# A change to a kernel

A Trainium2 kernel in raw Bass. Each change is traced through the code before it is run; then its result is given, and at the end why.

## The inputs

The reference program's inputs, by name, type and shape:

~~~text
x: float32 [6250, 64]
src: int32 [200000]
dst: int32 [200000]
edge_attr_64: float32 [200000, 64]
L0_gnn_Wl1: float32 [64, 64]
L0_gnn_bl1: float32 [64]
L0_gnn_Wr1: float32 [64, 64]
L0_gnn_br1: float32 [64]
L0_gnn_We1: float32 [64, 64]
L0_gnn_att1: float32 [64]
L0_gnn_bo1: float32 [64]
L0_gnn_Wl2: float32 [64, 64]
L0_gnn_bl2: float32 [64]
L0_gnn_Wr2: float32 [64, 64]
L0_gnn_br2: float32 [64]
L0_gnn_We2: float32 [64, 64]
L0_gnn_att2: float32 [64]
L0_gnn_bo2: float32 [64]
L0_gnn_Wskip: float32 [64, 64]
L0_gnn_bskip: float32 [64]
L1_gnn_eps: float32 []
L1_gnn_W1: float32 [64, 64]
L1_gnn_b1: float32 [64]
L1_gnn_W2: float32 [64, 64]
L1_gnn_b2: float32 [64]
L1_gnn_gamma: float32 [64]
L1_gnn_beta: float32 [64]
L2_gnn_qk_w: float32 [64, 64]
L2_gnn_qk_b: float32 [64]
L2_gnn_v_w: float32 [64, 64]
L2_gnn_v_b: float32 [64]
L2_gnn_o_w: float32 [64, 64]
L2_gnn_o_b: float32 [64]
L2_gnn_ln_g: float32 [64]
L2_gnn_ln_b: float32 [64]
L3_gnn_W1: float32 [64, 128]
L3_gnn_b1: float32 [128]
L3_gnn_W2: float32 [128, 64]
L3_gnn_b2: float32 [64]
~~~

## The kernel

This version passes the check below. Parts that the changes do not touch are left out, as marked.

~~~python
import concourse.bass as bass
from concourse import mybir
from contextlib import ExitStack
import numpy as np
F32 = mybir.dt.float32
BF16 = mybir.dt.bfloat16
I32 = mybir.dt.int32
I16 = mybir.dt.int16
ALU = mybir.AluOpType
ACT = mybir.ActivationFunctionType
AX = mybir.AxisListType
P = 128
N = 6250
D = 64
E = 200000
NT = -(-N // P)
NP = NT * P
GE = 512
GC = GE // P
# ... lines 20 to 23 left out
TG = 4
RING = 8
# ... lines 26 to 31 left out
IDLE = HB - 1
NCH = EP // P
# ... lines 34 to 40 left out
NWC = -(-NW // P)
# ... lines 42 to 45 left out
FREE = 16
ROW = D
# ... lines 48 to 52 left out
class Kit:
    def __init__(self, nc, ctx):
        self.nc, self.ctx = nc, ctx
    def sb(self, name, shape, dt=F32, ctx=None):
        return (ctx or self.ctx).enter_context(self.nc.sbuf_tensor(name, shape, dt))
    def ps(self, name, shape, dt=F32, ctx=None):
        return (ctx or self.ctx).enter_context(self.nc.psum_tensor(name, shape, dt))
    def sem(self, name):
        self.sems.append(self.held.enter_context(self.nc.semaphore(name)))
        return self.sems[-1]
def phase(build_phase):
# ... lines 64 to 68 left out
            def _(pool):
                for sem in k.sems:
                    pool.sem_clear(sem)
# ... lines 72 to 81 left out
        def _(dve):
            dve.memset(x_sb[:], 0.0).then_inc(s_z, 1)
            dve.memset(ones[:], 1.0)
        @block.sync
        def _(sp):
            sp.wait_ge(s_z, 1)
            sp.dma_start(x_sb[:, 0:full, :], x_d[0:full * P, :].rearrange("(t p) f -> p t f", p=P)).then_inc(s_x, 16)
            sp.dma_start(x_sb[0:N - full * P, full, :], x_d[full * P:N, :]).then_inc(s_x, 16)
            sp.wait_ge(s_x, 32)
# ... lines 91 to 140 left out
        def _(act):
            act.wait_ge(s_var, 1)
            act.activation(sd[:, 0:NT], var[:, 0:NT], ACT.Sqrt).then_inc(s_sd, 1)
def tile_groups():
    return [(a, min(a + TG, NT)) for a in range(0, NT, TG)]
@phase
def linear(nc, k, tag, h, w_d, width, out, ident):
    s_w, s_one = k.sem(tag + "_w"), k.sem(tag + "_one")
    s_turned, s_ht, s_made, s_out = (k.sem(tag + x) for x in ("_turned", "_ht", "_made", "_out"))
    groups = tile_groups()
    last = len(groups) - 1
    with ExitStack() as own:
        w_sb = k.sb(tag + "_w_sb", [D + 1, width], F32, own)
        ht = k.sb(tag + "_ht_sb", [D + 1, 2, TG * P], F32, own)
        turned = [k.ps(f"{tag}_tp{j}", [P, TG * P], F32, own) for j in range(2)]
        made = [k.ps(f"{tag}_mp{j}", [P, TG, P], F32, own) for j in range(2)]
        block = own.enter_context(nc.Block())
        @block.sync
        def _(sp):
            sp.dma_start(w_sb[:], w_d).then_inc(s_w, 16)
        @block.tensor
        def _(pe):
            def turn(g):
                a, z = groups[g]
                if g >= 2:
                    pe.wait_ge(s_ht, g - 1)
                for t in range(a, z):
                    op = pe.transpose(turned[g % 2][0:D, (t - a) * P:(t - a + 1) * P], h[:, t, :], ident[:])
                op.then_inc(s_turned, 1)
            def apply(g):
                a, z = groups[g]
                pe.wait_ge(s_ht, g + 1)
                if g >= 2:
                    pe.wait_ge(s_out, g - 1)
                for t in range(a, z):
                    op = pe.matmul(made[g % 2][:, t - a, 0:width], ht[:, g % 2, (t - a) * P:(t - a + 1) * P], w_sb[:],
                                   start=True, stop=True)
                op.then_inc(s_made, 1)
            turn(0)
            pe.wait_ge(s_w, 16)
            pe.wait_ge(s_one, 1)
            for g in range(1, last + 1):
                turn(g)
                apply(g - 1)
            apply(last)
        @block.scalar
        def _(act):
            for g, (a, z) in enumerate(groups):
                act.wait_ge(s_turned, g + 1)
                if g >= 2:
                    act.wait_ge(s_made, g - 1)
                n = (z - a) * P
                act.activation(ht[0:D, g % 2, 0:n], turned[g % 2][0:D, 0:n], ACT.Copy).then_inc(s_ht, 1)
        @block.vector
        def _(dve):
            dve.memset(ht[D:D + 1, :, :], 1.0).then_inc(s_one, 1)
            for g, (a, z) in enumerate(groups):
                dve.wait_ge(s_made, g + 1)
                dve.tensor_copy(out[:, a:z, 0:width], made[g % 2][:, 0:z - a, 0:width]).then_inc(s_out, 1)
@phase
def visit_list(nc, k, dstr_d, dst16_d, code_d, turns_sb, scr_d, ident):
    s_in, s_pad, s_16, s_mm, s_rt, s_bc = (k.sem("vl_" + x) for x in ("in", "pad", "i16", "minmax", "round", "bcast"))
    s_code, s_tr, s_c, s_out, s_io = (k.sem("vl_" + x) for x in ("code", "turned", "codei", "stored", "iota"))
    full = NG // P
    with ExitStack() as own:
        sb = lambda n, s, d=F32: k.sb("vl_" + n, s, d, own)
# ... lines 207 to 229 left out
        block = own.enter_context(nc.Block())
        @block.sync
        def _(sp):
            sp.wait_ge(s_pad, 1)
            rows = dstr_d.rearrange("(g e) -> g e", e=GE)
            sp.dma_start(dst[:, 0:full, :], rows[0:full * P, :].rearrange("(a p) e -> p a e", p=P)).then_inc(s_in, 16)
            sp.dma_start(dst[0:NG - full * P, full, :], rows[full * P:NG, :]).then_inc(s_in, 16)
# ... lines 237 to 251 left out
        def _(pool):
            pool.iota(rank[:], [[P, VCOLS]], base=0, channel_multiplier=1,
                      allow_small_or_imprecise_dtypes=True).then_inc(s_io, 1)
        @block.vector
        def _(dve):
# ... lines 257 to 326 left out
            dve.wait_ge(s_tr, 1)
# ... lines 328 to 331 left out
        def _(pe):
            pe.wait_ge(s_code, 1)
            pe.transpose(tp[:, 0, :], grp[:, 0:P], ident[:])
            pe.transpose(tp[0:VCOLS - P, 1, :], grp[:, P:VCOLS], ident[:]).then_inc(s_tr, 1)
def split3(dve, src, parts, rest):
    dve.tensor_copy(parts(0), src)
    dve.drain()
    dve.tensor_tensor(rest, src, parts(0), ALU.subtract)
    dve.drain()
    dve.tensor_copy(parts(1), rest)
    dve.drain()
    dve.tensor_tensor(rest, rest, parts(1), ALU.subtract)
    dve.drain()
    dve.tensor_copy(parts(2), rest)
    dve.drain()
class Counting:
    def __init__(self, k, ctx):
        sb = lambda n, s, d=F32: k.sb("adj_" + n, s, d, ctx)
# ... lines 350 to 357 left out
        self.tiles = sb("tiles", [P, 2, NT, WT, WD], BF16)
@phase
def adjacency_plan(nc, k, dstr_d, srcc_d, dstc_d, mm_d, wt_d, plan):
    s_in, s_mm, s_rt, s_bc, s_win, s_wt, s_tab = (k.sem("adj_" + x) for x in
                                                  ("in", "mm", "round", "bcast", "win", "wt", "tab"))
    s_cols, s_iota, s_set = k.sem("adj_cols"), k.sem("adj_iota"), k.sem("adj_set")
# ... lines 364 to 366 left out
    with ExitStack() as prep:
# ... lines 368 to 371 left out
        part = pb("part", [P, NCH], I32)
# ... lines 373 to 380 left out
        first = pb("first", [P, NWC])
        last = pb("last", [P, NWC])
        win_i = pb("win_i", [P, 2, NWC], I32)
        full = NCH // P
        block = prep.enter_context(nc.Block())
        @block.sync
        def _(sp):
            sp.wait_ge(s_set, 1)
            rows = dstr_d.rearrange("(c e) -> c e", e=P)
            sp.dma_start(dst[:, 0:full, :], rows[0:full * P, :].rearrange("(a p) e -> p a e", p=P)).then_inc(s_in, 16)
            sp.dma_start(dst[0:NCH - full * P, full, :], rows[full * P:NCH, :]).then_inc(s_in, 16)
# ... lines 392 to 405 left out
        def _(pool):
            f = dict(allow_small_or_imprecise_dtypes=True)
            pool.iota(iota_lo[:], [[1, P]], base=0, channel_multiplier=0, **f)
            pool.iota(iota_key[:], [[1, WD * NT]], base=0, channel_multiplier=0, **f)
            pool.iota(up[:], [[1, NCH]], base=1, channel_multiplier=0, **f)
            pool.iota(wlo[:], [[WD * P, NWC]], base=0, channel_multiplier=WD, **f)
            pool.iota(winbase[:], [[WD * NT, NW]], base=0, channel_multiplier=0, **f)
            pool.drain().then_inc(s_iota, 1)
        @block.vector
        def _(dve):
            dve.memset(dst[:, full, :], 0)
            dve.drain().then_inc(s_set, 1)
# ... lines 418 to 466 left out
def gat_tables(nc, k, tag, xlr, rows_d, xr_d):
    s_row, s_xr, s_out = k.sem(tag + "_rows"), k.sem(tag + "_xr"), k.sem(tag + "_rows_out")
    with ExitStack() as own:
        rows = k.sb(tag + "_rows_sb", [P, NT, ROW], F32, own)
# ... lines 471 to 473 left out
        block = own.enter_context(nc.Block())
        @block.vector
        def _(dve):
            dve.memset(none[:], 0.0)
            dve.tensor_copy(rows[:], xlr[:, :, 0:D])
            dve.drain().then_inc(s_row, 1)
            split3(dve, xlr[:, :, D:2 * D], lambda j: xr3[:, :, j, :], rest[:])
            dve.drain().then_inc(s_xr, 1)
        @block.sync
        def _(sp):
            sp.wait_ge(s_row, 1)
            sp.dma_start(rows_d.rearrange("(t p) f -> p t f", p=P), rows[:]).then_inc(s_out, 16)
            sp.dma_start(xr_d[HB:HB + 1, :, :].rearrange("b p f -> (b p) f"), none[:]).then_inc(s_out, 16)
            sp.wait_ge(s_xr, 1)
            for j in range(2):
                sp.dma_start(xr_d[0:HB, :, :].rearrange("(t b) p f -> b p t f", b=2)[j],
                             xr3[HALF * j:HALF * (j + 1), :, :, :].rearrange("p t q f -> p t (q f)")).then_inc(s_out, 16)
            sp.wait_ge(s_out, 64)
@phase
def gat_edges(nc, k, tag, ea_d, src_d, dst16_d, code_d, rows_d, xr_d, we_d, att_d, acc, top, ident,
# ... lines 494 to 496 left out
    s = {n: k.sem(f"{tag}_{n}") for n in names}
    delay = {"masked": 0, "message": 0, "fifth": 0, "relu": 1, "score": 1, "top": 2, "weight": 2, "turned": 2, "evac": 2,
             "sum": 3, "acc": 4, "topped": 3, "olded": 2}
    s_loaded = k.sem(tag + "_loaded")
    s_ld = [k.sem(f"{tag}_in{j}") for j in range(RING)]
    s_g = [k.ctx.enter_context(nc.semaphore(f"{tag}_rows{j}")) for j in range(RING)]
    s_hot = [k.sem(f"{tag}_hot_{x}") for x in ("first", "even", "odd")]
    s_used = [k.sem(f"{tag}_used_{x}") for x in ("first", "even", "odd")]
    s_window, s_empty, s_stored = (k.sem(f"{tag}_{x}") for x in ("window", "emptied", "stored"))
    w_first = second * (NW // 2)
    s_set, s_tab, s_w = k.sem(tag + "_set"), k.sem(tag + "_tab"), k.sem(tag + "_wts")
# ... lines 508 to 514 left out
    with ExitStack() as own:
        sb = lambda n, sh, d=F32: k.sb(f"{tag}_{n}", sh, d, own)
        codes = sb("codes", [1, VTAB + 2], I16)
        idx = sb("idx", [P, RING, GC], I32)
        rows = sb("rows", [P, RING, GC, D + 1])
# ... lines 520 to 536 left out
        sps = [k.ps(f"{tag}_sps{j}", [P, 512], F32, own) for j in range(2)]
# ... lines 538 to 540 left out
        block = own.enter_context(nc.Block())
        @block.sync
        def _(sp):
            sp.dma_start(codes[:, 0:VTAB], code_d.rearrange("(a b) -> a b", a=1)).then_inc(s_tab, 16)
            sp.dma_start(we[:], we_d).then_inc(s_w, 16)
            sp.dma_start(att[:], att_d).then_inc(s_w, 16)
            sp.wait_ge(s_tab, 16)
            sp.wait_ge(s_set, 3)
            group = sp.alloc_register(tag + "_group")
            pair = sp.alloc_register(tag + "_sp_pair")
            half = [sp.alloc_register(f"{tag}_half{j}") for j in range(2)]
            turns = sp.value_load(turns_sb[0:1, 0:1], min_val=1, max_val=VTAB // RING)
            with sp.Fori(0, turns) as i:
                for u in range(RING):
# ... lines 555 to 569 left out
                    sp.dma_start(idx[:, u, :], src_d[bass.ds(g, 1), :, :]).then_inc(s_ld[u], 16)
                    sp.dma_start(dstb[:, u, :], dst16_d[bass.ds(g, 1), :].to_broadcast([P, GE])).then_inc(s_ld[u], 16)
                    sp.dma_start(ea[:, u, :], ea_d[bass.ds(g, 1), :, :]).then_inc(s_ld[u], 16)
                    for j in range(2):
                        sp.dma_start(xr[HALF * j:HALF * (j + 1), u, :],
                                     xr_d[bass.ds(blocks[j], 1), :, :]).then_inc(s_ld[u], 16)
        @block.gpsimd
        def _(pool):
            turns = pool.value_load(turns_sb[0:1, 0:1], min_val=1, max_val=VTAB // RING)
            pool.wait_ge(s_set, 3)
# ... lines 580 to 590 left out
        def _(dve):
# ... lines 592 to 610 left out
            dve.wait_ge(s_w, 32)
            dve.tensor_scalar(att[:], att[:], -1.0, None, ALU.mult)
            dve.drain().then_inc(s_set, 1)
            for n in ("masked", "relu", "top", "acc", "topped", "olded"):
                dve.sem_inc(s[n], FREE)
            dve.wait_ge(s_set, 3)
# ... lines 617 to 620 left out
            pair = dve.alloc_register(tag + "_dve_pair")
# ... lines 622 to 627 left out
            def hot(slot, w):
                c = dve.snap(here, min_val=0, max_val=NCH + SPARE - 1)
                dve.tensor_scalar(plan.hot_lo[:, slot, :], plan.iota_lo[:], plan.low[:, bass.ds(c, 1)], None, ALU.is_equal)
                dve.tensor_scalar(plan.hot_key[:, slot, :], plan.iota_key[:], plan.winbase[:, bass.ds(w, 1)],
                                  plan.key[:, bass.ds(c, 1)], ALU.add, ALU.is_equal).then_inc(s_hot[slot], 1)
            def count_edges(step):
# ... lines 634 to 636 left out
                with dve.Fori(0, dve.snap(span[1], min_val=1, max_val=NCH // 2)):
                    turn = dve.snap(pair_turn, min_val=1, max_val=1 << 24)
                    for b in range(2):
                        dve.reg_add(here, here, 1)
                        dve.wait_ge(s_used[1 + b], turn)
                        hot(1 + b, w)
                    dve.reg_add(pair_turn, pair_turn, 1)
            def turn(i, woven):
                tiles = [dve.snap(r, min_val=0, max_val=IDLE) for r in carry]
                for u in range(TURN):
# ... lines 647 to 653 left out
                    node = iota_node[:, bass.ds(t, 1)]
# ... lines 655 to 658 left out
                    dve.tensor_copy(top[:, bass.ds(tb, 1)], newtop[:, (u - 3) % 2:(u - 3) % 2 + 1]).then_inc(s["topped"], 1)
# ... lines 660 to 669 left out
                    dve.tensor_copy(oldtop[:, o:o + 1], top[:, bass.ds(tm, 1)]).then_inc(s["olded"], 1)
# ... lines 671 to 691 left out
        def _(act):
            for n in ("fifth", "weight", "evac"):
                act.sem_inc(s[n], FREE)
            act.sem_inc(s_set, 1)
            act.wait_ge(s_set, 3)
# ... lines 697 to 699 left out
            def visit(step, u):
                j = (u - 2) % 2
                act.wait_ge(s["top"], count("top", step, 2))
                act.wait_ge(s["turned"], count("turned", step, 4))
# ... lines 704 to 711 left out
                act.activation(relu[:, j, :], mps[j][:, 0:GE // 2], ACT.Copy, scale=0.2).then_inc(s["fifth"], 1)
                j = (u - 2) % 2
                act.wait_ge(s["turned"], count("turned", step, 2))
                act.wait_ge(s["sum"], count("sum", step, 4))
                act.activation(wtsT[:, j, :], tps[:], ACT.Copy).then_inc(s["evac"], 1)
            def empty(step, u, slot, part):
                act.wait_ge(s_window, step + 1)
                to = plan.tiles[:, bass.ds(slot, 1), :, part, :]
                act.activation(to.rearrange("p a h d -> p (a h) d"),
                               counts[u % 2][:, 0:WD * NT].rearrange("p (d h) -> p h d", h=NT), ACT.Copy).then_inc(s_empty, 1)
            def store(step, turn, to, what):
                act.wait_ge(s_empty, step + 3)
                act.wait_ge(s_stored, turn)
                act.dma_start(to, what).then_inc(s_stored, 16)
            half = NT // 2
# ... lines 727 to 737 left out
            with act.Fori(0, half) as i:
                slot = act.snap(i & 1, min_val=0, max_val=1)
# ... lines 740 to 751 left out
            act.wait_ge(s_stored, (half + 1) * 16 + 16)
        @block.tensor
        def _(pe):
            pe.wait_ge(s_w, 32)
            for n in ("message", "score", "turned", "sum"):
                pe.sem_inc(s[n], FREE)
            pe.sem_inc(s_set, 1)
            pe.wait_ge(s_set, 3)
            turns = pe.value_load(turns_sb[0:1, 0:1], min_val=1, max_val=VTAB // RING)
            for sem in s_used:
                pe.sem_inc(sem, 1)
# ... lines 763 to 765 left out
            def count_edges(step, bank):
# ... lines 767 to 773 left out
                with pe.Fori(0, pairs):
                    turn = pe.snap(pair_turn, min_val=1, max_val=1 << 24)
                    for b in range(2):
                        pe.wait_ge(s_hot[1 + b], turn)
# ... lines 778 to 780 left out
            def turn(i, woven):
                for u in range(RING):
# ... lines 783 to 793 left out
                    for c in (0, 2, 1, 3):
                        last = pe.matmul(mps[j][64 * (c // 2):64 * (c // 2) + 64, P * (c % 2):P * (c % 2) + P],
                                         rows[:, v, c, 0:D], ident[:], start=False, stop=(c % 2 == 1))
                    last.then_inc(s["message"], 1)
# ... lines 798 to 800 left out
                    for h in range(2):
                        last = pe.matmul(sps[j][:, h * (GE // 2):(h + 1) * (GE // 2)], att[:, h, :], relu[:, j, :],
                                         start=True, stop=True)
                    last.then_inc(s["score"], 1)
# ... lines 805 to 809 left out
                    for c in range(GC):
                        last = pe.transpose(tps[:, c * P:(c + 1) * P], wts[:, j, c * P:(c + 1) * P], ident[:])
                    last.then_inc(s["turned"], 1)
# ... lines 813 to 815 left out
                    for c in range(GC):
                        last = pe.matmul(aps[:, 0:D + 1], wtsT[:, j, c * P:(c + 1) * P], rows[:, v, c, 0:D + 1],
                                         start=(c == 0), stop=(c == GC - 1))
                    last.then_inc(s["sum"], 1)
# ... lines 820 to 824 left out
def gat_merge(nc, k, tag, acc, top):
    s_diff, s_exp = k.sem(tag + "_merge_diff"), k.sem(tag + "_merge_exp")
    with ExitStack() as own:
        odd = k.sb(tag + "_odd_top", [P, NT], F32, own)
# ... lines 829 to 834 left out
        block = own.enter_context(nc.Block())
        @block.vector
        def _(dve):
# ... lines 838 to 847 left out
            dve.wait_ge(s_exp, 1)
# ... lines 849 to 855 left out
        def _(act):
            act.wait_ge(s_diff, 1)
            act.activation(fall[:], fall[:], ACT.Exp).then_inc(s_exp, 1)
def gat_mean(nc, k, acc, out, bias_sb, st, add=None):
    with nc.Block() as block:
        @block.vector
        def _(dve):
            whole = acc[:].rearrange("p (t b) f -> p t b f", b=2)[:, :, 0, :]
            dve.tensor_scalar(st[:, 0, 0:NT], whole[:, :, D], 1e-16, None, ALU.add)
            dve.drain()
            dve.reciprocal(st[:, 1, 0:NT], st[:, 0, 0:NT])
            dve.drain()
            dve.tensor_tensor(out[:], whole[:, :, 0:D], per_node(st[:, 1, :]), ALU.mult)
            dve.drain()
            dve.tensor_tensor(out[:], out[:], bias_sb[:].unsqueeze(1).to_broadcast([P, NT, D]), ALU.add)
            if add is not None:
                dve.drain()
                dve.tensor_tensor(out[:], out[:], add[:], ALU.add)
@phase
def propagate(nc, k, tag, adj_d, src, parts, out, deg, scale=None):
    HOLD = 4
    s_in = [k.sem(f"{tag}_in{j}") for j in range(HOLD)]
    s_parts, s_mm, s_st, s_out = (k.sem(tag + x) for x in ("_parts", "_mm", "_staged", "_out"))
    W = 3 * D + 1
    LEFT = NT % HOLD
    with ExitStack() as own:
# ... lines 882 to 886 left out
        block = own.enter_context(nc.Block())
        @block.sync
        def _(sp):
            def tile(t, b):
                sp.wait_ge(s_mm, t + 1)
                sp.dma_start(adj[:, b, :], adj_d[bass.ds(t, 1), :, :].rearrange("a p f -> (a p) f")).then_inc(s_in[b], 16)
            with sp.Fori(0, NT // HOLD) as i:
                for b in range(HOLD):
                    tile(i * HOLD + b, b)
            for b in range(LEFT):
                tile(NT - LEFT + b, b)
        @block.tensor
        def _(pe):
            pe.sem_inc(s_mm, HOLD)
            pe.wait_ge(s_parts, 1)
            def tile(t, turn, b):
                pe.wait_ge(s_st, t + 1)
                pe.wait_ge(s_in[b], turn * 16 + 16)
                pe.nop(nofuse=True)
                for hi in range(NT):
                    last = pe.matmul(banks[b % 2][:, 0:W], adj[:, b, hi * P:(hi + 1) * P], parts[:, hi, :],
                                     start=(hi == 0), stop=(hi == NT - 1))
                last.then_inc(s_mm, 1)
# ... lines 910 to 915 left out
        def _(act):
            act.sem_inc(s_st, 2)
            def tile(t, b):
                act.wait_ge(s_mm, t + (HOLD + 1))
                act.wait_ge(s_out, t + 1)
                act.activation(stage[:, b % 2, :], banks[b % 2][:, 0:W], ACT.Copy).then_inc(s_st, 1)
            with act.Fori(0, NT // HOLD) as i:
                for b in range(HOLD):
                    tile(i * HOLD + b, b)
            for b in range(LEFT):
                tile(NT - LEFT + b, b)
# ... lines 927 to 950 left out
def mlp(nc, k, tag, h, wa_d, hid, wb_d, bias_row, out, ident):
    s_w, s_one, s_turned, s_ht, s_first, s_hidden, s_made, s_out = (k.sem(tag + x) for x in (
        "_w", "_one", "_turned", "_ht", "_first", "_hidden", "_made", "_out"))
    kb = hid + bias_row
    groups = tile_groups()
    last = len(groups) - 1
    with ExitStack() as own:
        wa = k.sb(tag + "_wa", [D + 1, hid], F32, own)
        wb = k.sb(tag + "_wb", [kb, D], F32, own)
        ht = k.sb(tag + "_ht_sb", [D + 1, 2, TG * P], F32, own)
        h2 = k.sb(tag + "_h2_sb", [kb, 2, TG * P], F32, own)
        turned = [k.ps(f"{tag}_tp{j}", [P, TG * P], F32, own) for j in range(2)]
        hidden = [k.ps(f"{tag}_hp{j}", [P, TG * P], F32, own) for j in range(2)]
        made = [k.ps(f"{tag}_mp{j}", [P, 512], F32, own) for j in range(2)]
        block = own.enter_context(nc.Block())
        @block.sync
        def _(sp):
            sp.dma_start(wa[:], wa_d).then_inc(s_w, 16)
            sp.dma_start(wb[:], wb_d).then_inc(s_w, 16)
        @block.tensor
        def _(pe):
            def turn(g):
                a, z = groups[g]
                if g >= 2:
                    pe.wait_ge(s_ht, g - 1)
                for t in range(a, z):
                    op = pe.transpose(turned[g % 2][0:D, (t - a) * P:(t - a + 1) * P], h[:, t, :], ident[:])
                op.then_inc(s_turned, 1)
            def first(g):
                a, z = groups[g]
                n = (z - a) * P
                pe.wait_ge(s_ht, g + 1)
                if g >= 2:
                    pe.wait_ge(s_hidden, g - 1)
                pe.matmul(hidden[g % 2][0:hid, 0:n], wa[:], ht[:, g % 2, 0:n], start=True, stop=True).then_inc(s_first, 1)
# ... lines 986 to 995 left out
            pe.wait_ge(s_w, 32)
            pe.wait_ge(s_one, 1)
# ... lines 998 to 1005 left out
        def _(act):
            for g, (a, z) in enumerate(groups):
                n = (z - a) * P
                act.wait_ge(s_first, g + 1)
                if g >= 2:
                    act.wait_ge(s_made, g - 1)
                act.activation(h2[0:hid, g % 2, 0:n], hidden[g % 2][0:hid, 0:n], ACT.Relu).then_inc(s_hidden, 1)
        @block.vector
        def _(dve):
# ... lines 1015 to 1017 left out
            dve.drain().then_inc(s_one, 1)
# ... lines 1019 to 1023 left out
            for g, (a, z) in enumerate(groups):
                n = (z - a) * P
                dve.wait_ge(s_turned, g + 1)
                if g >= 2:
                    dve.wait_ge(s_first, g - 1)
                dve.tensor_copy(ht[0:D, g % 2, 0:n], turned[g % 2][0:D, 0:n]).then_inc(s_ht, 1)
# ... lines 1030 to 1034 left out
def batch_norm(nc, k, z, h, x, ones, gb_d):
    s_g, s_sq, s_mm, s_var, s_sd, s_row, s_bp = (k.sem("bn_" + n) for n in
                                                 ("gb", "sq", "sums", "var", "sd", "row", "bcast"))
    lastp = N - (NT - 1) * P
    with ExitStack() as own:
        sb = lambda n, s: k.sb("bn_" + n, s, F32, own)
# ... lines 1041 to 1048 left out
        block = own.enter_context(nc.Block())
        wide = lambda v: v.unsqueeze(1).to_broadcast([P, NT, D])
        @block.sync
        def _(sp):
            sp.dma_start(gb[:], gb_d.rearrange("(o a) b -> o a b", o=1)).then_inc(s_g, 16)
        @block.vector
        def _(dve):
# ... lines 1056 to 1058 left out
            dve.tensor_reduce(sums[:, 0, :], z[:, 0:NT - 1, :].rearrange("p t f -> p f t"), AX.X, ALU.add)
# ... lines 1060 to 1069 left out
            dve.tensor_reduce(sums[:, 1, :], sq[:, 0:NT - 1, :].rearrange("p t f -> p f t"), AX.X, ALU.add)
# ... lines 1071 to 1087 left out
            dve.tensor_tensor(z[:], z[:], wide(bc[:, 1, :]), ALU.add)
            dve.drain()
            dve.scalar_tensor_tensor(z[:], z[:], 0.0, h[:], ALU.max, ALU.add)
            dve.drain()
            dve.tensor_tensor(x[:], x[:], z[:], ALU.add)
        @block.tensor
        def _(pe):
            for j in range(2):
                pe.wait_ge(s_sq, j + 1)
                pe.matmul(tot[:, 64 * j:64 * j + D], ones[:], sums[:, j, :], start=True, stop=True).then_inc(s_mm, 1)
            pe.wait_ge(s_row, 1)
            pe.matmul(bp[:, 0:2 * D], ones[0:1, :], row[:].rearrange("o a f -> o (a f)"), start=True, stop=True).then_inc(s_bp, 1)
        @block.scalar
        def _(act):
# ... lines 1102 to 1108 stand in the diff
    PIECE = 7
    NPC = NT // PIECE
    SLOTS_IN = 4
    Q = 4
    quads = [(a, min(a + Q, NT)) for a in range(0, NT, Q)]
    NQD = len(quads)
# ... lines 1115 to 1156 stand in the diff
        sums = k.sb("at_sums", [P, GT * P], F32, own)
        dens = k.sb("at_dens", [P, GT * P], F32, own)
        den = k.sb("at_den", [P, 2, GT], F32, own)
        sps = [k.ps(f"at_s{j}", [P, 512], F32, own) for j in range(4)]
        vps = k.ps("at_v", [P, 512], F32, own)
        dps = k.ps("at_d", [P, 512], F32, own)
        fps = k.ps("at_f", [P, 512], F32, own)
        block = own.enter_context(nc.Block())
        ex_slot = lambda c: c % 4 if c < END else 4
        wt_slot = lambda c: c % 8 if c < END else 8
        folded = fps[:, 0:GT * (D + 1)].rearrange("p (a f) -> p a f", f=D + 1)
        def weights_of(g, c):
            return g * NT + (c + 1 + AHEAD)
        def quads_of(g, j):
            return g * NQD + (j + 1 + FREE)
        @block.sync
        def _(sp):
            def group(g, tiles):
                for p in range(NPC):
                    free = weights_of(g, p * PIECE - 22) if p >= 4 else weights_of(g, p * PIECE - 15 if p < 3 else -22)
                    sp.wait_ge(s_weight, free)
# ... lines 1178 to 1198 stand in the diff
                if j == 0:
                    pe.wait_ge(s_evac, g + 1)
# ... lines 1201 to 1207 stand in the diff
                    last = pe.matmul(dps[32 * h:32 * h + 32, 0:w], ones[:, 0:32], wt[:, wt_slot(c), 0:w],
                                     start=(c < 4), stop=(c + 4 >= NT))
                last.then_inc(s_quad, 1)
            def turn_back(g, tiles):
                pe.wait_ge(s_evac, g + 2)
                pe.wait_ge(s_out, g + 1)
                for a in range(tiles):
                    at = slice(a * P, a * P + P)
# ... lines 1216 to 1234 stand in the diff
        @block.scalar
        def _(act):
            act.sem_inc(s_exp, FREE)
            act.sem_inc(s_evac, 1)
            def evacuate(g, tiles):
                w = tiles * P
                act.wait_ge(s_quad, quads_of(g, NQD - 1))
                act.wait_ge(s_fold, g + 1)
                act.nop(nofuse=True)
                act.activation(sums[:, 0:w], vps[:, 0:w], ACT.Copy)
                act.activation(dens[:, 0:w], dps[:, 0:w], ACT.Copy).then_inc(s_evac, 1)
            def group(g, tiles, first=False):
                for c in range(NT):
                    w = tiles * P
                    act.wait_ge(s_score, g * NT + (c + 1))
                    act.wait_ge(s_weight, weights_of(g, c - 4 if 4 <= c < END else c - 5 if c < 4 else -1))
                    act.activation(ex[:, ex_slot(c), 0:w], sps[c % 4][:, 0:w], ACT.Exp, scale=1.0 / 8.0).then_inc(s_exp, 1)
                    if c == 7 and not first:
                        evacuate(g - 1, GT)
            group(0, GT, True)
            with act.Fori(1, GROUPS) as g:
# ... lines 1256 to 1270 stand in the diff
                    dve.wait_ge(s_in[p % SLOTS_IN], g * (16 if p == 3 else 32) + 16 * (1 + p // 4))
                dve.wait_ge(s_clip, g * NT + (c + 1))
                dve.wait_ge(s_quad, quads_of(g, c // Q - 2) if 8 <= c < END else quads_of(g, c // Q - 3) if c < 8 else quads_of(g, -1))
                view = lambda s: s.rearrange("p (a d) -> p a d", d=P)
                dve.tensor_tensor(view(wt[:, wt_slot(c), 0:tiles * P]), view(ex[:, ex_slot(c), 0:tiles * P]),
                                  adj[:, p % SLOTS_IN, 0:tiles, (c % PIECE) * P:(c % PIECE + 1) * P], ALU.mult
                                  ).then_inc(s_weight, 1)
            def finish(g, tiles):
                dve.wait_ge(s_fold, g + 2)
                dve.tensor_scalar(den[:, 0, 0:tiles], folded[:, 0:tiles, D], 1e-30, None, ALU.max)
                dve.drain()
                dve.reciprocal(den[:, 1, 0:tiles], den[:, 0, 0:tiles])
                dve.drain()
# ... lines 1284 to 1296 stand in the diff
            group(GROUPS, LAST)
            finish(GROUPS, LAST)
def add_wide(nc, k, x, y, scale=None, shift=None, relu=False):
    with nc.Block() as block:
        @block.vector
        def _(dve):
            if scale is not None:
                dve.tensor_tensor(y[:], y[:], scale[:].unsqueeze(1).to_broadcast([P, NT, D]), ALU.mult)
                dve.drain()
                dve.tensor_tensor(y[:], y[:], shift[:].unsqueeze(1).to_broadcast([P, NT, D]), ALU.add)
                dve.drain()
            dve.tensor_tensor(x[:], x[:], y[:], ALU.add)
def gin_input(nc, k, z, h, eps_sb):
    with nc.Block() as block:
        @block.vector
        def _(dve):
            dve.tensor_scalar(eps_sb[:], eps_sb[:], 1.0, None, ALU.add)
            dve.drain()
            dve.scalar_tensor_tensor(z[:], h[:], eps_sb[:, 0:1], z[:], ALU.mult, ALU.add)
@phase
def degree_scale(nc, k, deg, dinv):
    s_d, s_r = k.sem("deg_plus"), k.sem("deg_root")
    with nc.Block() as block:
        @block.vector
        def _(dve):
            dve.tensor_scalar(deg[:, 0:NT], deg[:, 0:NT], 1.0, None, ALU.add).then_inc(s_d, 1)
            dve.wait_ge(s_r, 1)
            dve.reciprocal(dinv[:, 0:NT], dinv[:, 0:NT])
        @block.scalar
        def _(act):
            act.wait_ge(s_d, 1)
            act.activation(dinv[:, 0:NT], deg[:, 0:NT], ACT.Sqrt).then_inc(s_r, 1)
def gcn_output(nc, k, z, y, dinv, bias=None, x=None):
    with nc.Block() as block:
        @block.vector
        def _(dve):
            dve.tensor_tensor(z[:], z[:], y[:], ALU.add)
            dve.drain()
            dve.tensor_tensor(z[:], z[:], per_node(dinv), ALU.mult)
            if bias is not None:
                dve.drain()
                dve.tensor_tensor(z[:], z[:], bias[:].unsqueeze(1).to_broadcast([P, NT, D]), ALU.add)
                dve.drain()
                dve.tensor_tensor(x[:], x[:], z[:], ALU.add)
STAGE = "full"
def build(nc, ins, out_d, stage):
    ctx = ExitStack()
    with ctx:
        k = Kit(nc, ctx)
        dram = lambda n, s, d: nc.dram_tensor(n, s, d).ap()
# ... lines 1347 to 1353 left out
        adj_d = dram("adj_scr", (NT, P, NT * P), BF16)
        node = lambda n, c, w=D, d=F32: k.sb(n, [P, NT, w], d, c)
        x = node("x_sb", ctx)
        h = node("h_sb", ctx)
        ident = k.sb("ident", [P, P])
        ones = k.sb("ones", [P, P])
        identb = k.sb("identb", [P, P], BF16)
# ... lines 1361 to 1367 left out
        visit_list(nc, k, ins["dst_row"], dst16_d, code_d, turns, scr_d, ident)
        def norm(tag, src, dst, **kw):
            with ExitStack() as own:
                layer_norm(nc, k, tag, src, dst, node(tag + "_tmp", own), stats, **kw)
        norm("ln0", x, h, relu_out=True)
        with ExitStack() as lay:
            plan = Counting(k, lay)
            adjacency_plan(nc, k, ins["dst_row"], ins["src_c"], ins["dst_c"], mm_d, wt_d, plan)
            g = node("g_sb", lay)
            for n in (1, 2):
                tag = f"gat{n}"
                with ExitStack() as edges:
                    with ExitStack() as own:
                        xlr = node(tag + "_xlr", own, 2 * D)
                        linear(nc, k, tag + "_lin", h if n == 1 else g, ins[f"wlr{n}"], 2 * D, xlr, ident)
# ... lines 1383 to 1385 left out
                    gat_edges(nc, k, tag, ins["ea"], ins["src_g"], dst16_d.rearrange("(g e) -> g e", e=GE), code_d,
                              rows_d, xr_d, ins[f"we{n}"], ins[f"att{n}"], acc, top, ident, iota_node, turns, plan, adj_d, n - 1)
# ... lines 1388 to 1390 left out
                    else:
                        with ExitStack() as own:
                            skip = node("skip", own)
                            linear(nc, k, "skip", h, ins["wskip"], D, skip, ident)
# ... lines 1395 to 1401 left out
        if stage == "L0":
            return store_nodes(nc, k, x, out_d)
        norm("ln1", x, h, relu_out=True)
        z = node("z_sb", ctx)
        deg = k.sb("deg", [P, NT + 1])
        dinv = k.sb("dinv", [P, NT + 1])
        with ExitStack() as own:
            parts = node("gin_parts", own, 3 * D + 1, BF16)
            propagate(nc, k, "gin_sum", adj_d, h, parts, z, deg)
        gin_input(nc, k, z, h, eps_sb)
        mlp(nc, k, "gin_mlp", z, ins["gin_w1"], D, ins["gin_w2"], 1, z, ident)
        batch_norm(nc, k, z, h, x, ones, ins["gin_gb"])
        if stage == "L1":
# ... lines 1415 to 1425 stand in the diff
            return store_nodes(nc, k, x, out_d)
        norm("ln3", x, h, relu_out=True)
        degree_scale(nc, k, deg, dinv)
        parts = node("gcn_parts", ctx, 3 * D + 1, BF16)
        propagate(nc, k, "gcn1_sum", adj_d, h, parts, z, None, scale=dinv)
        gcn_output(nc, k, z, h, dinv)
        mlp(nc, k, "gcn_mlp", z, ins["gcn_w1"], P, ins["gcn_w2"], 0, h, ident)
        propagate(nc, k, "gcn2_sum", adj_d, h, parts, z, None, scale=dinv)
        gcn_output(nc, k, z, h, dinv, vec["gcn_b2"], x)
        store_nodes(nc, k, x, out_d)
def add_pair(nc, k, out, a, h):
    with nc.Block() as block:
        @block.vector
        def _(dve):
            dve.tensor_tensor(out[:], a[:, :, 0:D], h[:], ALU.add)
@phase
def load_vectors(nc, k, ins, vec, eps_sb):
    s = k.sem("vectors_in")
    with nc.Block() as block:
        @block.sync
        def _(sp):
            for n, v in vec.items():
                sp.dma_start(v[:], ins[n].to_broadcast([P, D])).then_inc(s, 16)
            sp.dma_start(eps_sb[:], ins["eps"].to_broadcast([P, 1])).then_inc(s, 16)
            sp.wait_ge(s, 16 * (len(vec) + 1))
@phase
def store_nodes(nc, k, x, out_d):
    s = k.sem("stored")
    full = N // P
    with nc.Block() as block:
        @block.sync
        def _(sp):
            sp.dma_start(out_d[0:full * P, :].rearrange("(t p) f -> p t f", p=P), x[:, 0:full, :]).then_inc(s, 16)
            sp.dma_start(out_d[full * P:N, :], x[0:N - full * P, full, :]).then_inc(s, 16)
            sp.wait_ge(s, 32)
# ... lines 1461 to 1498 left out
def kernel(**inputs):
# ... lines 1500 to 1503 left out
    ins = {n: nc.dram_tensor(f"in_{n}", v.shape, mybir.dt.from_np(v.dtype), kind="ExternalInput").ap()
# ... lines 1505 to 1509 left out
~~~

## The check

Each version is built for the chip and then run in the instruction-level simulator with its race detector on. The run must end, and the outputs must be finite and agree with the reference within bounds. A version can fail by a data race, a semaphore race, a deadlock, NaN or inf, wrong values, a read of memory that it has not written, or a refusal by the build. The simulator fills memory that was never written with NaN and refuses most reads of bytes that still belong to an earlier tile.

## Change 1, to the kernel above

~~~diff
--- before.py
+++ after.py
@@ -1102,7 +1102,74 @@
             act.wait_ge(s_var, 1)
             act.activation(st[:, 1, :], st[:, 0, :], ACT.Sqrt).then_inc(s_sd, 1)
 @phase
-def attention(nc, k, adj_d, qkv, out, ident, identb, ones):
+def keys_and_values(nc, k, h, w_d, keys, values, ident):
+    s_w, s_one, s_turned, s_ht, s_keys, s_vals, s_kout, s_vout = (
+        k.sem("kv_" + x) for x in ("w", "one", "turned", "ht", "keys", "values", "keys_out", "values_out"))
+    groups = tile_groups()
+    last = len(groups) - 1
+    with ExitStack() as own:
+        wk = k.sb("kv_wk", [D + 1, 2, D], F32, own)
+        wv = k.sb("kv_wv", [D + 1, D], F32, own)
+        ht = k.sb("kv_ht", [D + 1, 2, TG * P], F32, own)
+        turned = [k.ps(f"kv_tp{j}", [P, TG * P], F32, own) for j in range(2)]
+        kp = [k.ps(f"kv_kp{j}", [P, TG * P], F32, own) for j in range(2)]
+        vp = [k.ps(f"kv_vp{j}", [P, 512], F32, own) for j in range(2)]
+        block = own.enter_context(nc.Block())
+        @block.sync
+        def _(sp):
+            for j in range(2):
+                sp.dma_start(wk[:, j, :], w_d[:, 0:D]).then_inc(s_w, 16)
+            sp.dma_start(wv[:], w_d[:, D:2 * D]).then_inc(s_w, 16)
+        @block.tensor
+        def _(pe):
+            def turn(g):
+                a, z = groups[g]
+                if g >= 2:
+                    pe.wait_ge(s_ht, g - 1)
+                for t in range(a, z):
+                    op = pe.transpose(turned[g % 2][0:D, (t - a) * P:(t - a + 1) * P], h[:, t, :], ident[:])
+                op.then_inc(s_turned, 1)
+            def apply(g):
+                a, z = groups[g]
+                n = (z - a) * P
+                pe.wait_ge(s_ht, g + 1)
+                if g >= 2:
+                    pe.wait_ge(s_kout, g - 1)
+                    pe.wait_ge(s_vout, g - 1)
+                    pe.nop(nofuse=True)
+                pe.matmul(kp[g % 2][:, 0:n], wk[:].rearrange("p a f -> p (a f)"), ht[:, g % 2, 0:n],
+                          start=True, stop=True).then_inc(s_keys, 1)
+                for t in range(a, z):
+                    op = pe.matmul(vp[g % 2][:, (t - a) * D:(t - a + 1) * D], ht[:, g % 2, (t - a) * P:(t - a + 1) * P],
+                                   wv[:], start=True, stop=True)
+                op.then_inc(s_vals, 1)
+            turn(0)
+            pe.wait_ge(s_w, 48)
+            pe.wait_ge(s_one, 1)
+            for g in range(1, last + 1):
+                turn(g)
+                apply(g - 1)
+            apply(last)
+        @block.scalar
+        def _(act):
+            for g, (a, z) in enumerate(groups):
+                act.wait_ge(s_turned, g + 1)
+                if g >= 2:
+                    act.wait_ge(s_vals, g - 1)
+                n = (z - a) * P
+                act.activation(ht[0:D, g % 2, 0:n], turned[g % 2][0:D, 0:n], ACT.Copy).then_inc(s_ht, 1)
+        @block.vector
+        def _(dve):
+            dve.memset(ht[D:D + 1, :, :], 1.0).then_inc(s_one, 1)
+            for g, (a, z) in enumerate(groups):
+                n = (z - a) * P
+                dve.wait_ge(s_keys, g + 1)
+                dve.tensor_copy(keys[:, a:z, :].rearrange("p t n -> p (t n)"), kp[g % 2][:, 0:n]).then_inc(s_kout, 1)
+                dve.wait_ge(s_vals, g + 1)
+                dve.tensor_copy(values[:, a:z, :].rearrange("p t f -> p (t f)"), vp[g % 2][:, 0:(z - a) * D]
+                                ).then_inc(s_vout, 1)
+@phase
+def attention(nc, k, adj_d, keys, values, out, ident, ones):
     GT = 4
     GROUPS = NT // GT
     LAST = NT - GROUPS * GT
@@ -1115,42 +1182,14 @@
     END = NT - 1
     AHEAD = 64
     LOW, HIGH = float(np.exp(-5.0)), float(np.exp(5.0))
-    s_set, s_tr, s_copied = k.sem("at_set"), [k.sem(f"at_turned{j}") for j in range(2)], [k.sem(f"at_copied{j}") for j in range(2)]
+    s_set, s_ask = k.sem("at_set"), k.sem("at_ask")
     s_in = [k.sem(f"at_in{j}") for j in range(SLOTS_IN)]
     s_score, s_exp, s_clip, s_weight, s_quad, s_evac, s_fold, s_out = (
         k.sem("at_" + n) for n in ("score", "exp", "clipped", "weight", "quad", "evac", "folded", "out"))
     with ExitStack() as own:
-        sides = k.sb("at_sides", [P, NT, 5, P], BF16, own)
         fold = k.sb("at_fold", [P, D], F32, own)
         pick = k.sb("at_pick", [P, 1], F32, own)
-        with ExitStack() as prep:
-            split = k.sb("at_split", [P, NT, 3, D], BF16, prep)
-            turned = [k.ps(f"at_turned{j}", [P, 5, P], BF16, prep) for j in range(4)]
-            block = prep.enter_context(nc.Block())
-            @block.vector
-            def _(dve):
-                split3(dve, qkv[:, :, 0:D], lambda j: split[:, :, j, :], out[:])
-                dve.tensor_tensor(fold[:], ident[:, 0:D], ident[:, D:P], ALU.add)
-                dve.tensor_reduce(pick[:], ident[:].rearrange("p (a b) -> p a b", b=32)[:, :, 0], AX.X, ALU.add)
-                dve.drain().then_inc(s_set, 1)
-                for t in range(0, NT, 2):
-                    dve.wait_ge(s_tr[0], t // 2 + 1)
-                    dve.tensor_copy(sides[:, t, :, :], turned[t % 4][:]).then_inc(s_copied[0], 1)
-            @block.scalar
-            def _(act):
-                for t in range(1, NT, 2):
-                    act.wait_ge(s_tr[1], t // 2 + 1)
-                    act.activation(sides[:, t, :, :], turned[t % 4][:], ACT.Copy).then_inc(s_copied[1], 1)
-            @block.tensor
-            def _(pe):
-                pe.wait_ge(s_set, 1)
-                for t in range(NT):
-                    if t >= 4:
-                        pe.wait_ge(s_copied[t % 2], t // 2 - 1)
-                    for c, pair in enumerate(((0, 1), (2, 0), (0, 0), (1, 1), (0, 2))):
-                        for half, part in enumerate(pair):
-                            last = pe.transpose(turned[t % 4][half * D:half * D + D, c, :], split[:, t, part, :], identb[:])
-                    last.then_inc(s_tr[t % 2], 1)
+        ask = k.sb("at_ask", [P, 2, GT, P], F32, own)
         adj = k.sb("at_adj", [P, SLOTS_IN, GT, PIECE * P], BF16, own)
         ex = k.sb("at_ex", [P, 5, GT * P], F32, own)
         wt = k.sb("at_wt", [P, 9, GT * P], F32, own)
@@ -1178,21 +1217,32 @@
                     sp.dma_start(adj[:, p % SLOTS_IN, 0:tiles, :],
                                  adj_d[bass.ds(g * GT, tiles), :, p * PIECE * P:(p + 1) * PIECE * P].rearrange("a p f -> p a f")
                                  ).then_inc(s_in[p % SLOTS_IN], 16)
-            with sp.Fori(0, GROUPS) as g:
+            def ask_next(g, tiles):
+                sp.dma_start(ask[:, bass.ds(g & 1, 1), 0:tiles, :].rearrange("p o a n -> p (o a) n"),
+                             keys[:, bass.ds(g * GT, tiles), :]).then_inc(s_ask, 16)
+            sp.dma_start(ask[:, 0, :, :], keys[:, 0:GT, :]).then_inc(s_ask, 16)
+            sp.dma_start(ask[:, 1, :, :], keys[:, GT:2 * GT, :]).then_inc(s_ask, 16)
+            group(0, GT)
+            with sp.Fori(1, GROUPS - 1) as g:
+                sp.wait_ge(s_score, g * NT)
+                ask_next(g + 1, GT)
                 group(g, GT)
+            sp.wait_ge(s_score, (GROUPS - 1) * NT)
+            sp.dma_start(ask[:, GROUPS % 2, 0:LAST, :], keys[:, GROUPS * GT:NT, :]).then_inc(s_ask, 16)
+            group(GROUPS - 1, GT)
             group(GROUPS, LAST)
         @block.tensor
         def _(pe):
             pe.sem_inc(s_quad, FREE)
-            def scores(g, j, tiles):
+            pe.wait_ge(s_set, 1)
+            def scores(g, j, tiles, odd):
                 for c in range(*quads[j]):
                     before = g * NT + (c - 3 if c >= 4 else c - 4 if c else 0)
                     pe.wait_ge(s_exp, before + FREE)
-                    to = sps[c % 4][:, 0:tiles * P]
-                    ask = lambda part: sides[:, bass.ds(g * GT, tiles), 2 + part, :]
-                    pe.matmul(to, sides[:, c, 1, :], ask(2), start=True, stop=False)
-                    pe.matmul(to, sides[:, c, 0, :], ask(1), start=False, stop=False)
-                    pe.matmul(to, sides[:, c, 0, :], ask(0), start=False, stop=True).then_inc(s_score, 1)
+                    rows = slice(c % 2 * D, c % 2 * D + D)
+                    pe.matmul(sps[c % 4][:, 0:tiles * P], keys[rows, c, :],
+                              ask[rows, odd, 0:tiles, :].rearrange("p a n -> p (a n)"),
+                              start=True, stop=True).then_inc(s_score, 1)
             def total(g, j, tiles):
                 a, z = quads[j]
                 w = tiles * P
@@ -1201,7 +1251,7 @@
                 pe.wait_ge(s_weight, weights_of(g, z - 1))
                 for c in range(a, z):
                     h = c % 2
-                    pe.matmul(vps[h * D:h * D + D, 0:w], qkv[:, c, D:2 * D], wt[:, wt_slot(c), 0:w],
+                    pe.matmul(vps[h * D:h * D + D, 0:w], values[:, c, :], wt[:, wt_slot(c), 0:w],
                               start=(c < 2), stop=(c + 2 >= NT))
                 for c in range(a, z):
                     h = c % 4
@@ -1216,19 +1266,22 @@
                     pe.matmul(folded[:, a, 0:D], sums[:, at], fold[:], start=True, stop=True)
                     last = pe.matmul(folded[:, a, D:D + 1], dens[:, at], pick[:], start=True, stop=True)
                 last.then_inc(s_fold, 1)
-            def group(g, tiles, first=False):
+            def group(g, tiles, odd, first=False):
+                pe.wait_ge(s_ask, g * 16 + 16)
                 for j in range(NQD):
-                    scores(g, j, tiles)
+                    scores(g, j, tiles, odd)
                     if j >= 2:
                         total(g, j - 2, tiles)
                     elif not first:
                         total(g - 1, NQD - 2 + j, GT)
                     if j == 3 and not first:
                         turn_back(g - 1, GT)
-            group(0, GT, True)
-            with pe.Fori(1, GROUPS) as g:
-                group(g, GT)
-            group(GROUPS, LAST)
+            group(0, GT, 0, True)
+            with pe.Fori(0, GROUPS // 2 - 1) as i:
+                group(i * 2 + 1, GT, 1)
+                group(i * 2 + 2, GT, 0)
+            group(GROUPS - 1, GT, 1)
+            group(GROUPS, LAST, 0)
             total(GROUPS, NQD - 2, LAST)
             total(GROUPS, NQD - 1, LAST)
             turn_back(GROUPS, LAST)
@@ -1256,15 +1309,26 @@
                 group(g, GT)
             group(GROUPS, LAST)
             evacuate(GROUPS, LAST)
-        @block.vector
-        def _(dve):
+        @block.gpsimd
+        def _(pool):
+            def clip(g, c, w):
+                e = ex[:, ex_slot(c), 0:w]
+                pool.wait_ge(s_exp, g * NT + (c + 1 + FREE))
+                pool.tensor_scalar(e, e, HIGH, LOW, ALU.min, ALU.max).then_inc(s_clip, 1)
+            def group(g, tiles):
+                for c in range(NT):
+                    clip(g, c, tiles * P)
+            with pool.Fori(0, GROUPS) as g:
+                group(g, GT)
+            group(GROUPS, LAST)
+        @block.vector
+        def _(dve):
+            dve.tensor_tensor(fold[:], ident[:, 0:D], ident[:, D:P], ALU.add)
+            dve.tensor_reduce(pick[:], ident[:].rearrange("p (a b) -> p a b", b=32)[:, :, 0], AX.X, ALU.add)
+            dve.drain().then_inc(s_set, 1)
             dve.sem_inc(s_weight, AHEAD)
             dve.sem_inc(s_out, 1)
             dve.sem_inc(s_fold, 1)
-            def clip(g, c, w):
-                e = ex[:, ex_slot(c), 0:w]
-                dve.wait_ge(s_exp, g * NT + (c + 1 + FREE))
-                dve.tensor_scalar(e, e, HIGH, LOW, ALU.min, ALU.max).then_inc(s_clip, 1)
             def weigh(g, c, tiles):
                 p = c // PIECE
                 if c % PIECE == 0:
@@ -1284,13 +1348,10 @@
                 dve.tensor_tensor(out[:, bass.ds(g * GT, tiles), :], folded[:, 0:tiles, 0:D],
                                   den[:, 1, 0:tiles].unsqueeze(2).to_broadcast([P, tiles, D]), ALU.mult).then_inc(s_out, 1)
             def group(g, tiles, first=False):
-                clip(g, 0, tiles * P)
-                for c in range(1, NT):
-                    clip(g, c, tiles * P)
-                    weigh(g, c - 1, tiles)
+                for c in range(NT):
+                    weigh(g, c, tiles)
                     if c == 20 and not first:
                         finish(g - 1, GT)
-                weigh(g, END, tiles)
             group(0, GT, True)
             with dve.Fori(1, GROUPS) as g:
                 group(g, GT)
@@ -1415,11 +1476,12 @@
             return store_nodes(nc, k, x, out_d)
         norm("ln2", x, h, relu_out=True)
         with ExitStack() as own:
-            qkv = node("qkv", own, 2 * D)
-            linear(nc, k, "qkv_lin", h, ins["w_qkv"], 2 * D, qkv, ident)
-            attention(nc, k, adj_d, qkv, z, ident, identb, ones)
-            linear(nc, k, "o_lin", z, ins["w_o"], D, qkv, ident)
-            add_pair(nc, k, z, qkv, h)
+            keys = k.sb("keys", [P, NT, P], F32, own)
+            values = node("values", own)
+            keys_and_values(nc, k, h, ins["w_qkv"], keys, values, ident)
+            attention(nc, k, adj_d, keys, values, z, ident, ones)
+            linear(nc, k, "o_lin", z, ins["w_o"], D, values, ident)
+            add_pair(nc, k, z, values, h)
         norm("at_ln", z, z)
         add_wide(nc, k, x, z, vec["ln_g"], vec["ln_b"])
         if stage == "L2":
~~~

### Trace

1. Hunks in order.
 - New phase `keys_and_values`: buffers `wk`, `wv`, `ht`; PSUM `turned`, `kp`, `vp` (2 banks each); eight semaphores; outputs `keys` [P,49,128] and `values` [P,49,64].
 - `attention` signature: `keys`, `values` replace `qkv`; `identb` goes.
 - `s_tr`, `s_copied` go; `s_ask` comes; `sides` and the prep block go; `ask` [P,2,4,128] comes.
 - Sync: SBUF-to-SBUF copies from `keys` to `ask`, group 0 peeled, last two groups peeled.
 - Tensor: `scores` is one matmul over 64 rows, with parity `odd`; `s_ask` and `s_set` waits; loop unrolled by two.
 - `total` reads `values`.
 - Clip moves from vector to gpsimd; `fold` and `pick` move into the main vector block; `weigh` loop simplified.
 - `build` allocates `keys` and `values`, and `o_lin` writes `values`.

2. Constants: N=6250, so NT=49; TG=4 gives 13 groups, the last being tile 48 alone. GT=4, GROUPS=12, LAST=1, NQD=13, END=48.

3. `keys_and_values` weights. `wk` is filled twice with `w_d[:, 0:D]` and `wv` once; three increments of 16, and `pe.wait_ge(s_w, 48)` takes all of them. The matmul gives 128 output partitions, rows 0-63 and 64-127 both holding the key projection. The old code used columns 0:D for both sides of the score, so one set of keys is consistent.

4. Slot reuse there. Group 0: PE turns into `turned[0]`, ACT copies to `ht[:,0]` (s_ht=1), PE turns group 1, then apply(0) waits s_ht>=1. Group 2: turn waits s_ht>=1, ACT waits s_vals>=1, and s_vals comes after the key matmul in PE order. apply(2) waits s_kout>=1 and s_vout>=1, which frees `kp[0]` and `vp[0]`. Last, g=12: n=128, waits 11, same slots as g=10. `ht` row 64 is set by `memset`, covered by s_one. Four value outputs share one bank, each with start=True; the Trainium skill's PSUM page says this clears bits and not data, and no group accumulates across them. Six banks are used. This phase closes.

5. Space and operands in `attention`. Per partition, `sides` (49*5*128*2 = 62720 bytes) goes; `ask` adds 4096 and `values` 12544. Space falls. PSUM is 4+3 banks. gpsimd `tensor_scalar` works on `ex`, which is SBUF. `keys[rows, c, :]` and `ask[rows, ...]` start on the same partition, 0 or 64, with an output of at most 512 fp32 columns.

6. Could different row tiles meet in one bank? c uses `sps[c % 4]`, so c and c+4 have equal parity. Tile 48 uses bank 0 with rows 0-63, and the next group's tile 0 does too. c=1 reuses the bank of tile 45, also odd. The s_exp waits are g*49+c-3+16 for c>=4 (exp c-4 finished), and g*49-3+16 for c=1 (exp 45 of the previous group). No meeting.

7. Clip on gpsimd. Pool waits s_exp >= g*49+c+1+16, rewrites `ex` and increments s_clip; `weigh` waits s_clip >= g*49+c+1; ACT rewrites the slot only behind s_weight. Pool alone increments s_clip. `fold` and `pick` are drained into s_set, which PE waits for before anything. DVE `finish(g-1)` at c=20 needs the fold at PE's j=3, which needs ACT's evacuation at c=7, which needs total(g-1,12) at j=1; each lies earlier than what depends on it.

8. Overwriting of `ask`. Loop trip g=1: sync waits s_score >= 49, then writes half 0 with group 2's keys; group 0 has been scored. Trip g=10: waits 490, writes half 1 for group 11; group 9 is done. After the loop: waits 539, writes half 0 for tile 48; group 10 is done. PE takes parity 1,0 in pairs for groups 1..10, then 11 with 1 and 12 with 0. Increments: 2+10+1=13 copies, 208, and the last wait is 12*16+16=208. Counts match and the overwrite direction is ordered.

9. Could sync and PE wait on each other? Sync issues all adjacency pieces of group 0 before waiting for s_score>=49, and group 0's scores need only group 0's weights. Group 1's pieces follow that wait, and no group 0 score needs them. The same holds for middle trips and for the end. No cycle.

10. Does PE's wait show that the right copy has landed? Sync writes:
 `sp.dma_start(ask[:, 0, :, :], keys[:, 0:GT, :]).then_inc(s_ask, 16)`
 `sp.dma_start(ask[:, 1, :, :], keys[:, GT:2 * GT, :]).then_inc(s_ask, 16)`
 with no wait between. PE for g=0 executes `pe.wait_ge(s_ask, g * 16 + 16)`, that is s_ask>=16, then reads `ask[rows, 0, ...]`. Both copies are in flight on the same semaphore. The Trainium skill's DMA page says that completion is not FIFO per issuing engine, and that with two DMAs in flight on one semaphore a wait for the first's count can pass on increments of the second. Value 16 may be made by the second copy, or by a mix. The first copy is then not known to have landed.

11. Is there another order that closes this? PE's other waits before the first score are s_set, from DVE, and s_exp, met by the initial increment of 16. Neither concerns `ask`. Sync has no s_ask wait anywhere. So nothing closes it.

12. Later trips. At g=1 sync waits only s_score>=49, reachable once the group 0 copy has landed; the group 1 copy is not proved finished when group 2's copy is issued on the same semaphore. PE's s_ask>=32 for group 1 can again be filled by either. The same fault repeats through the loop. By contrast `s_in` is one semaphore per slot, and the next piece for a slot waits on weights that consumed the earlier one, so its increments do not overlap.

13. Weighing: the build seems to have no objection, the arithmetic is the same score without the three-part split, and no deadlock was found. The fault is s_ask: the first PE wait on it has two unordered DMA increments that can meet it, on every schedule, since both copies are issued at once. The consequence would be a read of unlanded `ask` data, but its direct form is an ambiguous semaphore wait. The forecast is a semaphore race at PE's first `s_ask` wait.

Verdict before the run: it fails with a semaphore race (chance of passing: 8 in 100).

### Result

The version failed with a semaphore race.

~~~text
SemaphoreRace: PE (I-8828) waits for semaphore $120 at_ask >= 16, which can be met by SP (I-8690) (incremented it to 16) and also by SP (I-8691) (incremented it to 32): on hardware the wait may pass after either.
~~~

## Trying a fix

Steps 10 and 12 found this: I-8690 and I-8691 are likely the group 0 and group 1 copies, either able to meet PE's `at_ask` >= 16. Each copy must be issued only after earlier ones land; waits in sync supply that without splitting the semaphore or unrolling its loop.

~~~diff
--- before.py
+++ after.py
@@ -1222,11 +1222,14 @@
                              keys[:, bass.ds(g * GT, tiles), :]).then_inc(s_ask, 16)
             sp.dma_start(ask[:, 0, :, :], keys[:, 0:GT, :]).then_inc(s_ask, 16)
+            sp.wait_ge(s_ask, 16)
             sp.dma_start(ask[:, 1, :, :], keys[:, GT:2 * GT, :]).then_inc(s_ask, 16)
             group(0, GT)
             with sp.Fori(1, GROUPS - 1) as g:
                 sp.wait_ge(s_score, g * NT)
+                sp.wait_ge(s_ask, g * 16 + 16)
                 ask_next(g + 1, GT)
                 group(g, GT)
             sp.wait_ge(s_score, (GROUPS - 1) * NT)
+            sp.wait_ge(s_ask, GROUPS * 16)
             sp.dma_start(ask[:, GROUPS % 2, 0:LAST, :], keys[:, GROUPS * GT:NT, :]).then_inc(s_ask, 16)
             group(GROUPS - 1, GT)
~~~

Sync waits for 16, then 32 through 176 in trips 1 to 10, then 192, each the total of the copies already issued. Every later increment then follows those that PE's wait counts. Earlier copies need nothing behind these waits, so no cycle arises. Buffers and totals stay as they were. The remaining risk is a fault in the moved clip or the new projection that the first stop hid; the trace found none. Chance of passing: 86 in 100.

The patched version passed the check.

The run confirms that three waits in sync remove the race and that no later fault stops the check; the patched version was not run on a chip. The patch cures the fault. It gives up the overlap of copies into different halves, which one semaphore per half would keep, and the first adjacency pieces are now issued behind the group 0 copy's landing. No run tested the three waits apart. The try's "must" is too strict: a copy issued only after PE has passed its wait for the earlier one would be safe too.

## Why change 1 failed

The rule for DMA copies still in flight is that a wait for a count is safe against an increment it does not count only if that increment is ordered after the wait, or after the increments that it counts. The group 1 copy's increment is ordered after neither: sync waits for nothing between the two copies, and by the Trainium skill's DMA page completion is not FIFO per issuing engine. Before the change the score operands lay in `sides`, written by vector and scalar in the prep block, so no copy had to land.

On a chip. PE could read `ask` half 0 before it has landed. The DMA page reports such stale reads on trn2; for this kernel it is not run.

The trace in hindsight. The forecast was right. Step 10 decided it, and step 11 showed that no other wait covers `ask`. Step 8's recounts hold: 13 copies give 208, the same as the last PE wait, and SP's score waits run from 49 to 490 and then 539. Step 12's repeat at 32 agrees with the code, but the message reports only the first wait; the patch mends both. Step 13's "the build seems to have no objection" was a guess, which the simulated run confirms. The code behind steps 3 to 7 stands in the patched version, which passes, so the check finds no fault in it.

To carry over. When a change double-buffers through DMA, check whether two copies can be in flight on one semaphore while a consumer waits for the first one's count. Either the next copy is issued only after the earlier one has landed, or after the consumer has passed its wait for it, or each slot has its own semaphore, or the consumer waits for the total of all the copies that can be in flight. With one semaphore per slot, the same rule still holds among the copies of that slot.
